# A change to a kernel

A Trainium2 kernel in Tile for eight cores. Each change is traced through the code before it is run; then its result is given, and at the end why.

## The inputs

From the reference program:

~~~python
kernel_name = 'mk_macaron_d2_jaxref_r8_5e8ad3'
~~~

The reference program's inputs, by name, type and shape, before any split over the cores:

~~~text
L0_attn_x: bfloat16 [1, 2048, 256]
L0_attn_Wqd: bfloat16 [256, 64]
L0_attn_Wqu: bfloat16 [64, 256]
L0_attn_Wqr: bfloat16 [64, 1024]
L0_attn_Wkvd: bfloat16 [256, 64]
L0_attn_Wku: bfloat16 [64, 256]
L0_attn_Wvu: bfloat16 [64, 256]
L0_attn_Wkr: bfloat16 [256, 64]
L0_attn_Wo: bfloat16 [256, 256]
L0_ffn_gate_w: bfloat16 [8, 256]
L0_ffn_gate_b: bfloat16 [8]
L0_ffn_w1: bfloat16 [8, 512, 256]
L0_ffn_b1: bfloat16 [8, 512]
L0_ffn_w2: bfloat16 [8, 256, 256]
L0_ffn_b2: bfloat16 [8, 256]
L1_attn_wq_idx: bfloat16 [256, 2048]
L1_attn_wk_idx: bfloat16 [256, 128]
L1_attn_w_iw: bfloat16 [256, 16]
L1_attn_wq: bfloat16 [256, 2048]
L1_attn_wk: bfloat16 [256, 128]
L1_attn_wv: bfloat16 [256, 128]
L1_attn_wo: bfloat16 [2048, 256]
L1_ffn_W1: bfloat16 [1024, 256]
L1_ffn_W2: bfloat16 [256, 1024]
L1_ffn_W3: bfloat16 [1024, 256]
~~~

## The kernel

This version passes the check below. Parts that the changes do not touch are left out, as marked.

~~~python
import numpy as np
import ml_dtypes
import concourse.bass as bass
import concourse.tile as tile
from concourse import mybir
BF = mybir.dt.bfloat16
F32 = mybir.dt.float32
I32 = mybir.dt.int32
AF = mybir.ActivationFunctionType
OP = mybir.AluOpType
AX = mybir.AxisListType
NEG = -1e30
GROUPS = [list(range(8))]
SHIFT1 = 25.0
SHIFT2 = 15.0
LMIN = 1e-22
LMAX = 1e30
LTINY = 1e-36
ALL = ("core_a", "core_b", "hbm")
def input_shard_spec():
    return {
        "L0_ffn_w1": (ALL, None, None),
        "L0_ffn_w2": (ALL, None, None),
        "L1_ffn_W1": (ALL, None),
        "L1_ffn_W3": (ALL, None),
    }
def _bf(a):
    return np.ascontiguousarray(a).astype(ml_dtypes.bfloat16)
def _hadamard(n):
    h = np.ones((1, 1), np.float32)
    while h.shape[0] < n:
        h = np.block([[h, h], [h, -h]])
    return h
def _constants():
    c = {}
    p = np.arange(128)
    ident = np.eye(128, dtype=np.float32)
    sel = np.zeros((128, 128), np.float32)
    sel[np.arange(64), 64 + np.arange(64)] = 1
    sel[64 + np.arange(64), 64 + np.arange(64)] = 1
    bd = (p[:, None] // 16 == np.arange(8)[None, :]).astype(np.float32)
    hv = np.array([4 * q + hh for hh in range(4) for q in range(2)])
    bdv = (p[:, None] // 16 == hv[None, :]).astype(np.float32)
    d32 = (p[:, None] % 32 == np.arange(32)[None, :]).astype(np.float32)
    s4 = (p[:, None] // 32 == np.arange(4)[None, :]).astype(np.float32)
    rep = np.zeros((128, 128), np.float32)
    rep[p, :] = (p[:, None] % 32 == np.arange(128)[None, :] % 32)
    oh = np.zeros((128, 8, 128), np.float32)
    for e in range(8):
        oh[e, e, :] = 1
    c["cb"] = _bf(np.concatenate([ident, _hadamard(128) / 32.0, sel, bd, bdv, d32, s4, rep, oh.reshape(128, 1024)], axis=1))
    freqs = 1.0 / 10000.0 ** (np.arange(0, 64, 2, dtype=np.float32) / 64)
    h8 = _hadamard(8)
    cs = np.zeros((8, 128, 768 + 8), np.float32)
    mk = np.zeros((8, 128, 64 + 1024), np.float32)
    for r in range(8):
        t = (8 * np.arange(256) + r).astype(np.float32)
        ang = np.outer(t, freqs)
        cos = np.tile(np.cos(ang), (1, 2)).T
        sin = np.concatenate([-np.sin(ang), np.sin(ang)], axis=1).T
        cs[r, :, :256] = np.concatenate([cos, sin], axis=0)
        cs[r, :64, 256:512] = 1
        cs[r, 64:, 256:512] = cos
        cs[r, 64:, 512:768] = sin
        cs[r, :, 768:] = h8[r][None, :]
        R, jk = p // 16, p % 16
        for kb in range(2):
            for jj in range(32):
                mk[r, :, kb * 32 + jj] = (8 * (jj - 16 * kb - jk) + r - R >= 0)
        s = np.arange(1024)
        sR, sj = (s % 128) // 16, 16 * (s // 128) + s % 16
        ok = 8 * (p[:, None] - sj[None, :]) + r - sR[None, :] >= 0
        mk[r, :, 64:] = np.where(ok, 0.0, NEG)
    c["cs"] = cs
    c["mk"] = _bf(mk)
    return c
def kernel(tc, ins, outs):
    nc = tc.nc
    consts = _constants()
    cb_d = nc.inline_tensor(consts["cb"], name="k_cb")
    cs_d = nc.inline_tensor(consts["cs"], name="k_cs")
    mk_d = nc.inline_tensor(consts["mk"], name="k_mk")
    pid = nc.sync.partition_id()
    V, S, G, T = nc.vector, nc.scalar, nc.gpsimd, nc.tensor
    with tc.sbuf_pool(name="const", bufs=1) as cp, tc.sbuf_pool(name="work", bufs=2) as wp:
        wall = cp.tile([128, 8, 1536], BF, name="wall")
        fall = cp.tile([128, 8, 768], BF, name="fall")
        oall = cp.tile([128, 8, 512], BF, name="oall")
        k1all = oall[:, :, 0:256]
        k2all = cp.tile([128, 8, 768], BF, name="k2all")
        st_ = {}
        def psum_phase(i, nb, bufs=2):
            if "cm" in st_:
                st_["cm"].__exit__(None, None, None)
            st_["cm"] = tc.psum_pool(name="psum%d" % i, bufs=1, reuse_waits="tile")
            st_["p"] = st_["cm"].__enter__()
            st_["n"] = nb
            st_["b"] = bufs
        def s3(name):
            return st_["p"].tile([128, st_["n"], 512], F32, name=name, tag="s", bufs=st_["b"])
        def acc(name, dt=F32):
            return st_["p"].tile([128, 512 if dt == F32 else 1024], dt, name=name, tag="acc", bufs=8 - st_["b"] * st_["n"])
        psum_phase(0, 2, 3)
        x0 = cp.tile([128, 2, 256], BF, name="x0")
        wrm = cp.tile([128, 512], BF, name="wrm")
        G.memset(wrm[:], 0.0)
        cs = cp.tile([128, 776], F32, name="cs")
        mk = cp.tile([128, 64 + 1024], BF, name="mk")
        cb = cp.tile([128, 1588], BF, name="cb")
        wallf_warm = wrm[:]
        early = cp.tile([128, 3328], BF, name="early", tag="k2")
        w1n = early[:, 0:1024].rearrange("p (a b) -> p a b", a=2)
        w2n = early[:, 1024:1536].rearrange("p (a b) -> p a b", a=2)
        sid = early[:, 1536:2560].rearrange("p (a b) -> p a b", a=8)
        f1n = early[:, 2560:2816]
        f3n = early[:, 2816:3072]
        vt = early[:, 3072:3328]
        ms = tc.manual_schedule(engines={mybir.EngineType.PE, mybir.EngineType.Activation, mybir.EngineType.DVE, mybir.EngineType.Pool, mybir.EngineType.SP})
        ms.__enter__()
        S.dma_start(out=cb[:, 0:128], in_=cb_d[:, 0:128])
        S.dma_start(out=w1n, in_=ins["L0_ffn_w1"][0].rearrange("(c p two) d -> p c (two d)", c=2, p=128))
        xv = ins["L0_attn_x"][0].rearrange("(t p r) d -> r p t d", t=2, p=128, r=8)
        nc.sync.dma_start(out=x0[:], in_=xv[bass.ds(pid, 1)].rearrange("o p t d -> p (o t) d"))
        nc.sync.dma_start(out=w2n, in_=ins["L0_ffn_w2"][0].rearrange("(c p) d -> p c d", c=2))
        smt = cp.tile([128, 512], BF, name="smt")
        b2x = cp.tile([128, 256], BF, name="b2x")
        gbB = cp.tile([128, 8], BF, name="gbB")
        V.memset(smt[:], 0.0)
        V.memset(b2x[:], 0.0)
        nc.sync.dma_start(out=smt[32:40, 256:512], in_=ins["L0_ffn_gate_w"][:, :])
        nc.sync.dma_start(out=smt[0:16, 0:256], in_=ins["L0_ffn_b1"].rearrange("e (c n) -> (e c) n", c=2))
        nc.sync.dma_start(out=gbB[:], in_=ins["L0_ffn_gate_b"][:].unsqueeze(0).to_broadcast([128, 8]))
        nc.sync.dma_start(out=cb[:, 128:1588], in_=cb_d[:, 128:1588])
        nc.sync.dma_start(out=b2x[0:8, :], in_=ins["L0_ffn_b2"][:, :])
        oneh = cb[:, 564:1588].rearrange("p (e m) -> p e m", e=8)
        ident = cb[:, 0:128]
        had = cb[:, 128:256]
        sel = cb[:, 256:384]
        bdm = cb[:, 384:392]
        bdv = cb[:, 392:400]
        d32 = cb[:, 400:432]
        s4 = cb[:, 432:436]
        rep = cb[:, 436:564]
        csT = cs[:, 0:256]
        csk = cs[:, 256:768].rearrange("p (k t) -> p k t", k=2)
        sgn = cs[:, 768:776]
        mk01 = mk[:, 0:64].rearrange("p (b j) -> p b j", b=2)
        mneg = mk[:, 64:].rearrange("p (c s) -> p c s", c=2)
        def chunked(name, key, ncol, tag=None):
            t = cp.tile([128, 2, ncol], BF, name=name, tag=tag or name)
            nc.sync.dma_start(out=t[:], in_=ins[key].rearrange("(c p) n -> p c n", c=2))
            return t
        ones = cp.tile([128, 128], BF, name="ones")
        G.memset(ones[:], 1.0)
        cshift = cp.tile([128, 3], F32, name="cshift")
        G.memset(cshift[:, 2:3], 1.0)
        G.memset(cshift[:, 0:1], -SHIFT1)
        G.memset(cshift[:, 1:2], -SHIFT2)
        mhalf = cp.tile([128, 2], F32, name="mhalf")
        G.memset(mhalf[:], -0.5)
        scr = cp.tile([128, 1], F32, name="scr")
        def table(func, after):
            S.activation(scr[:], after, func, scale=0.0)
        table(AF.Silu, cshift[:, 0:1])
        wep = cp.tile([128, 2, 128], BF, name="wep")
        G.memset(wep[:], 0.0)
        with tc.collective(replica_groups=GROUPS, shared_outs=[wall[:], fall[:], k2all[:], oall[:]], sems=8) as cc:
            sw, sf, sk1, sk2, so, sw2, so2, sk3 = cc.sems
            wmine = cp.tile([128, 12, 128], BF, name="wmine")
            wflat = wmine[:].rearrange("p a b -> p (a b)")
            for part, nb in ((0, 8), (1, 4)):
                pt = acc("ptw", BF)
                for b in range(nb):
                    if part == 0:
                        two, c, dc = b // 4, (b // 2) % 2, b % 2
                        src = w1n[:, c, two * 256 + dc * 128: two * 256 + dc * 128 + 128]
                    else:
                        ic, hc = b // 2, b % 2
                        src = w2n[:, hc, ic * 128:(ic + 1) * 128]
                    T.transpose(pt[:, b * 128:(b + 1) * 128], src, ident)
                if part == 0:
                    S.copy(wflat[:, 0:512], pt[:, 0:512])
                    V.tensor_copy(wflat[:, 512:1024], pt[:, 512:1024])
                    cc.remote_dma_broadcast_einops(wall[:, :, 0:1024], wflat[:, 0:1024], remote_sem=sw, repeat="R p f -> S p R f")
                else:
                    S.copy(wflat[:, 1024:1536], pt[:, 0:512])
                    cc.remote_dma_broadcast_einops(wall[:, :, 1024:1536], wflat[:, 1024:1536], remote_sem=sw2, repeat="R p f -> S p R f")
            wqk = cp.tile([128, 2, 256], BF, name="wqk")
            G.tensor_copy(wqk[0:1, 0, 0:1], wmine[0:1, 0, 0:1])
            G.tensor_copy(wqk[0:1, 0, 1:2], wmine[0:1, 11, 0:1])
            for hf in range(2):
                nc.sync.dma_start(out=wqk[64 * hf:64 * hf + 64, 0, :], in_=ins["L0_attn_Wqu"][:, :])
            nc.sync.dma_start(out=wqk[0:64, 1, :], in_=ins["L0_attn_Wku"][:, :])
            nc.sync.dma_start(out=wqk[64:128, 1, :], in_=ins["L0_attn_Wvu"][:, :])
            won = chunked("won", "L0_attn_Wo", 256)
            wqrn = cp.tile([128, 16, 64], BF, name="wqrn", tag="a1x")
            for hf in range(2):
                nc.sync.dma_start(out=wqrn[64 * hf:64 * hf + 64], in_=ins["L0_attn_Wqr"].rearrange("l (h m) -> l h m", h=16))
            wqd = cp.tile([128, 2, 128], BF, name="wqd")
            for hf in range(2):
                nc.sync.dma_start(out=wqd[:, :, 64 * hf:64 * hf + 64], in_=ins["L0_attn_Wqd"].rearrange("(c p) n -> p c n", c=2))
            wkA = cp.tile([128, 2, 128], BF, name="wkA")
            nc.sync.dma_start(out=wkA[:, :, 0:64], in_=ins["L0_attn_Wkvd"].rearrange("(c p) n -> p c n", c=2))
            nc.sync.dma_start(out=wkA[:, :, 64:128], in_=ins["L0_attn_Wkr"].rearrange("(c p) n -> p c n", c=2))
            nc.sync.dma_start(out=cs[:], in_=cs_d[bass.ds(pid, 1)].rearrange("o p f -> p (o f)"))
            f2n = cp.tile([128, 2, 1024], BF, name="f2n", tag="mT")
            nc.sync.dma_start(out=f1n, in_=ins["L1_ffn_W1"][:, :])
            nc.sync.dma_start(out=f3n, in_=ins["L1_ffn_W3"][:, :])
            nc.sync.dma_start(out=f2n[:], in_=ins["L1_ffn_W2"].rearrange("(c p) h -> p c h", c=2))
            nc.sync.dma_start(out=mk[:], in_=mk_d[bass.ds(pid, 1)].rearrange("o p f -> p (o f)"))
            wki = chunked("wki", "L1_attn_wk_idx", 128)
            wiw = chunked("wiw", "L1_attn_w_iw", 16)
            wk = chunked("wk", "L1_attn_wk", 128)
            wv = chunked("wv", "L1_attn_wv", 128)
            uT = cp.tile([128, 2, 2, 128], BF, name="uT")
            bdk = cp.tile([128, 2, 2, 8, 64], BF, name="bdk", tag="v2")
            def prep_attn1_a():
                pu = acc("pu", BF)
                for i in range(2):
                    for dc in range(2):
                        T.transpose(pu[:, (2 * i + dc) * 128:(2 * i + dc + 1) * 128], wqk[:, i, dc * 128:(dc + 1) * 128], ident)
                S.copy(uT[:].rearrange("p a b c -> p (a b c)"), pu[:, 0:512])
            def prep_attn1_b():
                for i in range(2):
                    for dc in range(2):
                        G.tensor_tensor(bdk[:, i, dc], uT[:, 1, dc, i * 64:(i + 1) * 64].unsqueeze(1).to_broadcast([128, 8, 64]),
                                        (bdv if i else bdm).unsqueeze(2).to_broadcast([128, 8, 64]), OP.mult)
                for dc in range(2):
                    pa = acc("pa")
                    T.matmul(pa[:], uT[:, 0, dc, :], bdk[:, 0, dc].rearrange("p h m -> p (h m)"), start=True, stop=True)
                    S.copy(wqA[:, dc * 8:dc * 8 + 8, 0:64], pa[:].rearrange("p (h m) -> p h m", h=8))
            def prep_attn1_c(p2):
                for h0 in range(0, 4, 2):
                    pb = acc("pb")
                    for k in range(2):
                        hh = h0 + k
                        T.matmul(pb[:, k * 256:(k + 1) * 256], bdk[:, 1, p2, 2 * hh:2 * hh + 2, :].rearrange("p q m -> p (q m)"), won[:, p2, :], start=True, stop=True)
                    V.tensor_copy(wvo[:, p2 * 4 + h0:p2 * 4 + h0 + 2, :].rearrange("p a b -> p (a b)"), pb[:])
            wkB = cp.tile([128, 2, 128], BF, name="wkB")
            wqAZ = cp.tile([128, 2, 16, 128], BF, name="wqAZ", tag="wqi")
            wqA = wqAZ[:, 0]
            wqZ = wqAZ[:, 1]
            wvo = cp.tile([128, 8, 256], BF, name="wvo")
            G.memset(wkB[:, :, 0:64], 0.0)
            G.memset(wqA[:, :, 64:128], 0.0)
            def prep_attn1_z():
                G.tensor_copy(wkB[:, :, 64:96], wkA[:, :, 96:128])
                G.tensor_copy(wkB[:, :, 96:128], wkA[:, :, 64:96])
                S.copy(wqZ[:, :, 0:64], wqrn[:])
                S.copy(wqZ[:, :, 64:96], wqrn[:, :, 32:64])
                S.copy(wqZ[:, :, 96:128], wqrn[:, :, 0:32])
            fmine = cp.tile([128, 768], BF, name="fmine")
            def prep_ffn_a():
                pf = acc("pf", BF)
                for i, src in enumerate((f1n, f3n)):
                    for dc in range(2):
                        T.transpose(pf[:, (2 * i + dc) * 128:(2 * i + dc + 1) * 128], src[:, dc * 128:(dc + 1) * 128], ident)
                V.tensor_copy(fmine[:, 0:512], pf[:, 0:512])
                sg2 = cp.tile([128, 8], F32, name="sg2")
                V.tensor_scalar(sg2[:], k1m[:, 0:8], 0.0, None, OP.mult)
                V.tensor_tensor(sg2[:], sg2[:], sgn, OP.add)
                for a in range(8):
                    G.tensor_scalar(sid[:, a, :], ident, sg2[:, a:a + 1], None, OP.mult)
            def prep_ffn_b(dc):
                pvt = acc("pvt")
                for a in range(8):
                    T.matmul(pvt[:, 0:128], f2n[:, dc, a * 128:(a + 1) * 128], sid[:, a, :], start=(a == 0), stop=(a == 7))
                V.tensor_copy(vt[:, dc * 128:(dc + 1) * 128], pvt[:, 0:128])
            def prep_ffn_c():
                pw2 = acc("pw2")
                T.matmul(pw2[:, 0:256], had, vt, start=True, stop=True)
                V.tensor_copy(fmine[:, 512:768], pw2[:, 0:256])
                cc.remote_dma_broadcast_einops(fall[:], fmine[:], remote_sem=sf, repeat="R p f -> S p R f")
            def warm(n, tag="acc"):
                pd = acc("warm") if tag == "acc" else s3("warm")[:, 0]
                for _ in range(n):
                    T.matmul(pd[:, 0:512], ident, wallf_warm, start=True, stop=True)
            def layernorm(x, split=False, nwarm=0):
                st = wp.tile([128, 2, 6], F32, name="ln_st")
                ag = wp.tile([128, 2, 2], F32, name="ln_ag")
# ... lines 281 to 285 left out
                y2 = wp.tile([128, 2], F32, name="ln_y2")
                G.tensor_tensor(y2[:], ag[:, :, 1], mhalf[:], OP.pow)
                xn = wp.tile([128, 2, 256], BF, name="ln_xn")
# ... lines 289 to 294 left out
                xT = wp.tile([128, 4 if split else 2, 256], BF, name="ln_xTs" if split else "ln_xT", bufs=1 if split else 2)
                if split:
                    S.copy(xT[:, 0:2, :].rearrange("p a b -> p (a b)"), pt[:, 0:512])
                    xl = wp.tile([128, 2, 256], BF, name="ln_xl", bufs=1)
                    xf = wp.tile([128, 2, 256], F32, name="ln_xf", bufs=1)
# ... lines 300 to 310 left out
            def moe(x, xT, fill=None):
# ... lines 312 to 317 left out
                def hidden(e):
                    ph = ph_[e] = s3("moe_ph")
                    wv_ = wall[:, e, :].rearrange("p (b m) -> p b m", m=128)
                    for two in range(2):
                        for c in range(2):
                            for dc in range(2):
                                T.matmul(ph[:, two, c * 256:(c + 1) * 256], wv_[:, two * 4 + c * 2 + dc, :], xT[:, dc, :], start=(dc == 0), stop=(dc == 1))
                    th_[e] = wp.tile([128, 512], BF, name="moe_th", bufs=3)
                    for c in range(2):
                        k = 2 * e + c
                        S.activation(th_[e][:, c * 256:(c + 1) * 256], ph[:, 0, c * 256:(c + 1) * 256], AF.Silu, bias=b1c[:, 0, k:k + 1], scale=1.702)
                lg = wp.tile([128, 2, 8], F32, name="moe_lg")
                V.tensor_tensor(lg[:], plv, gbB[:].unsqueeze(1).to_broadcast([128, 2, 8]), OP.add)
                mx = wp.tile([128, 2, 8], F32, name="moe_mx")
                for t in range(2):
                    V.max(mx[:, t, :], lg[:, t, :])
                sm = wp.tile([128, 2, 1], F32, name="moe_sm")
                df = wp.tile([128, 2, 8], F32, name="moe_df")
                ex = wp.tile([128, 2, 8], F32, name="moe_ex")
                ms = wp.tile([128, 2, 8], F32, name="moe_ms")
# ... lines 338 to 345 left out
                web = cp.tile([128, 8, 256], BF, name="moe_web", tag="web")
# ... lines 347 to 356 left out
                weT = wp.tile([128, 256], BF, name="moe_weT", bufs=1)
# ... lines 358 to 366 left out
                for e in range(8):
                    uw = wp.tile([128, 2, 256], BF, name="moe_uw", bufs=2)
                    y = [wp.tile([128, 256], BF, name="moe_y%d" % c, bufs=2) for c in range(2)]
# ... lines 370 to 383 left out
                xo = wp.tile([128, 2, 256], F32, name="xres", bufs=2)
# ... lines 385 to 388 left out
            def ln_tile(x, t, xT):
                st = wp.tile([128, 6], F32, name="lt_st")
                ag = wp.tile([128, 2], F32, name="lt_ag")
                V.bn_stats(st[:], x[:, t, :])
                V.bn_aggr(ag[:], st[:])
                sm = wp.tile([128, 1], F32, name="lt_s")
# ... lines 395 to 397 left out
                xn = wp.tile([128, 256], BF, name="lt_xn")
# ... lines 399 to 403 left out
            def new_xT():
                return wp.tile([128, 2, 256], BF, name="ln_xT")
            def ffn_hidden(t, i, xT, silu=True):
# ... lines 407 to 412 left out
                th = wp.tile([128, 512], BF, name="ffn_th", bufs=2)
                y = wp.tile([128, 4, 128], BF, name="ffn_y", bufs=2)
# ... lines 415 to 420 left out
                ln_ = wp.tile([128, 512], BF, name="ffn_l", bufs=2)
                S.copy(ln_[:], ph[:, 1, :])
                u = wp.tile([128, 512], BF, name="ffn_u", bufs=2)
# ... lines 424 to 426 left out
            def ffn_down(po, i, y):
                for k in range(4):
                    T.matmul(po[:, 0:256], y[:, k, :], fall[:, 4 * i + k, 512:768], start=(i == 0 and k == 0), stop=(i == 1 and k == 3))
            def ffn_tile(x, t, xT, xo, silu):
                ya = ffn_hidden(t, 0, xT, silu)
                yb = ffn_hidden(t, 1, xT, silu)
                po = acc("ffn_po")
                ffn_down(po, 0, ya)
                ffn_down(po, 1, yb)
                V.scalar_tensor_tensor(xo[:, t, :], po[:, 0:256], 0.5 if silu else 0.25, x[:, t, :], OP.mult, OP.add)
            def unsafe(lsum, n, nsel=None):
                cl = wp.tile([128, 32], F32, name="gd_c", bufs=1)
                V.tensor_scalar(cl[:, 0:n], lsum, LMIN, LMAX, OP.max, OP.min)
                V.tensor_tensor(cl[:, 0:n], cl[:, 0:n], lsum, OP.not_equal)
                br = wp.tile([128, 1], F32, name="gd_r", bufs=1)
                V.tensor_reduce(br[:], cl[:, 0:n], AX.X, OP.max)
                if nsel is not None:
                    c2 = wp.tile([128, 2], F32, name="gd_n", bufs=1)
# ... lines 445 to 447 left out
                bb = wp.tile([128, 1], BF, name="gd_b", bufs=1)
# ... lines 449 to 451 left out
                fl = wp.tile([1, 1], I32, name="gd_f", bufs=1)
                V.tensor_copy(fl[:], pg[0:1, 0:1])
                return fl
            def load(fl):
                return nc.values_load(fl[0:1, 0:1], min_val=0, max_val=128)
            def pipeline(batches, front, mid, back, lag=1, extra={}):
                late = []
                def retire(b):
                    nonlocal late
                    nxt = back(b)
                    for f in late:
                        f()
                    late = nxt or []
# ... lines 465 to 483 left out
            gwT = cp.tile([128, 2, 8], BF, name="gwT")
            V.tensor_copy(gwT[:], psm[:, 256:512].rearrange("p (c m) -> p c m", c=2)[:, :, 32:40])
            b1c = cp.tile([128, 2, 16], F32, name="b1c")
            V.tensor_scalar(b1c[:, 0, :], psm[:, 0:16], 1.702, None, OP.mult)
            V.tensor_scalar(b1c[:, 1, :], psm[:, 128:144], 1.0, None, OP.add)
            x1 = moe(x0, xT1, fill=(lambda: (cc.wait_inc(sw, 16, acquire=[wall[:, :, 0:1024]]), V.tensor_scalar(b2x[:], b2x[:], 1.702, None, OP.mult)),
                               lambda: cc.wait_inc(sw2, 16, acquire=[wall[:, :, 1024:1536]]), prep_attn1_a, lambda: (prep_attn1_z(), prep_attn1_b())))
            ms.__exit__(None, None, None)
            mq = tc.manual_schedule(engines={mybir.EngineType.PE})
            mq.__enter__()
            table(AF.Exp, x1[:, 0, 0:1])
            psum_phase(1, 2, 2)
            xT = layernorm(x1, split=True, nwarm=2)
            pkA = acc("a1_pkA")
            pkB = acc("a1_pkB")
            pq = acc("a1_pq")
            for lo in (0, 2):
                for w, pk in ((wkA, pkA), (wkB, pkB), (wqd, pq)):
                    for i in range(2):
                        T.matmul(pk[:, 0:256], w[:, i, :], xT[:, lo + i, :], start=(lo + i == 0), stop=(lo + i == 3))
            k1m = cp.tile([128, 256], BF, name="k1m")
            kt = wp.tile([128, 2, 256], F32, name="a1_kt", bufs=1)
            V.tensor_tensor(kt[:, 0, :], pkA[:, 0:256], csk[:, 0, :], OP.mult)
            V.tensor_tensor(kt[:, 1, :], pkB[:, 0:256], csk[:, 1, :], OP.mult)
            V.tensor_tensor(k1m[:], kt[:, 0, :], kt[:, 1, :], OP.add)
            cc.remote_dma_broadcast_einops(k1all, k1m[:], remote_sem=sk1, repeat="R p f -> S p R f")
            qlT = wp.tile([128, 256], BF, name="a1_qlT", bufs=1)
            V.tensor_copy(qlT[:], pq[:, 0:256])
            V.tensor_tensor(qlT[64:128, :], pq[64:128, 0:256], qlT[64:128, :], OP.subtract)
            warm(2, "s")
            q1 = cp.tile([128, 16, 16, 16], BF, name="q1", tag="qa")
            def qfront(t, h4):
                pz, pa = acc("a1_pz"), acc("a1_pa")
                ql = qlT[:, t * 128:(t + 1) * 128]
                for k in range(4):
                    T.matmul(pz[:, k * 128:(k + 1) * 128], wqZ[:, 4 * h4 + k, :], ql, start=True, stop=True)
                for k in range(4):
                    T.matmul(pa[:, k * 128:(k + 1) * 128], wqA[:, 4 * h4 + k, :], ql, start=(k == 0), stop=False)
                zq = wp.tile([128, 4, 128], BF, name="a1_zq", tag="ffn_th", bufs=2)
                V.tensor_tensor(zq[:], pz[:].rearrange("p (k t) -> p k t", k=4), csT[:, t * 128:(t + 1) * 128].unsqueeze(1).to_broadcast([128, 4, 128]), OP.mult)
                return t, h4, pa, zq
            def qback(t, h4, pa, zq):
                s0 = 8 * (h4 % 2) + 4 * (h4 // 2)
                T.matmul(pa[:], sel, zq[:].rearrange("p k t -> p (k t)"), start=False, stop=True)
                (V.tensor_copy if t else S.copy)(q1[:, 8 * t:8 * t + 8, s0:s0 + 4, :], pa[:].rearrange("p (h g t) -> p g h t", h=4, g=8))
            prev = None
            for h4 in range(4):
                cur = qfront(0, h4)
                if prev:
                    qback(*prev)
                prev = cur
            qback(*prev)
            cc.wait_inc(sk1, 16, acquire=[oall[:]])
            k1 = cp.tile([128, 16, 128], BF, name="k1", tag="web")
            k1v = k1[:].rearrange("p b (r k) -> p b r k", r=8)
            k1a = k1all.rearrange("p r (b k) -> p b r k", b=16)
            v1 = cp.tile([128, 16, 66], BF, name="v1")
            G.memset(v1[:, :, 64:65], 1.0)
            def k1half(hf):
                V.tensor_copy(k1v[:, 8 * hf:8 * hf + 8], k1a[:, 8 * hf:8 * hf + 8])
            k1half(0)
            def v1half(hf):
                pv_ = acc("a1_pv", BF)
                for b in range(8):
                    T.transpose(pv_[:, b * 128:(b + 1) * 128], k1[:, hf * 8 + b, :], ident)
                V.tensor_copy(v1[:, hf * 8:hf * 8 + 8, 0:64], pv_[:].rearrange("p (b m) -> p b m", b=8)[:, :, 0:64])
            v1half(0)
            mq.__exit__(None, None, None)
            ot = cp.tile([128, 8, 256], BF, name="ot", tag="otb")
            x2 = wp.tile([128, 2, 256], F32, name="xres", bufs=2)
            sc1 = float(1.0 / np.sqrt(80.0))
            xT3 = new_xT()
            ls1 = cp.tile([128, 8, 4], F32, name="ls1")
            def proj1(t):
                py = acc("a1_py")
                for h in range(8):
                    T.matmul(py[:, 0:256], ot[:, h, t * 128:(t + 1) * 128], wvo[:, h, :], start=(h == 0), stop=(h == 7))
                V.tensor_tensor(x2[:, t, :], py[:, 0:256], x1[:, t, :], OP.add)
            def hardmask(t, m):
                t3 = t[:].rearrange("p (a h t) -> p a h t", a=2, h=16)
                def over(v):
                    return v.rearrange("p (a t) -> p a t", a=2).unsqueeze(2).to_broadcast([128, 2, 16, 16])
                V.tensor_tensor(t3, t3, over(m), OP.mult)
                mm = wp.tile([128, 32], F32, name="sf_mm", bufs=1)
                V.tensor_scalar(mm[:], m, 1e30, -1e30, OP.mult, OP.add)
                V.tensor_tensor(t3, t3, over(mm[:]), OP.add)
            def attn1():
                env = {}
                def front(b):
                    g, b0, nb = b
                    ps = s3("a1_s")
                    env[b] = ps
                    qg = q1[:, 2 * g:2 * g + 2].rearrange("p a h t -> p (a h t)")
                    for i in range(nb):
                        lo = 0 if b0 + i < 2 * g + 1 else 256
                        T.matmul(ps[:, i, 0:512 - lo], k1[:, b0 + i, :], qg[:, lo:512], start=True, stop=True)
                def mid(b):
                    g, b0, nb = b
                    ps = env[b]
                    pr = wp.tile([128, 2, 512], BF, name="prob", bufs=6)
                    N = 1024 - 256 * (b0 == 2 * g)
                    S.activation(pr[:].rearrange("p b n -> p (b n)")[:, 0:N], ps[:].rearrange("p b n -> p (b n)")[:, 0:N], AF.Exp, scale=sc1, bias=cshift[:, 0:1])
                    if b0 == 2 * g:
                        pv4 = pr[:, :, 0:256].rearrange("p b (h t) -> p b h t", h=16)
                        V.tensor_tensor(pv4, pv4, mk01[:, 0, 0:16].unsqueeze(1).unsqueeze(1).to_broadcast([128, 2, 16, 16]), OP.mult)
                    env[b] = pr
                def back(b):
                    g, b0, nb = b
                    nkb = 2 * g + 2
                    pr = env.pop(b)
                    if b0 == 0:
                        env["po"] = acc("a1_po")
                    pov = env["po"][:, 0:264].rearrange("p (q m) -> p q m", q=4)
                    for i in range(nb):
                        kb = b0 + i
                        lo = 0 if kb < 2 * g + 1 else 2
                        for q in range(lo, 4):
                            T.matmul(pov[:, q, 0:65], pr[:, i, (q - lo) * 128:(q - lo + 1) * 128], v1[:, kb, 0:65], start=(kb == 0 and q == 0), stop=(kb == nkb - 1 and q == 3))
                    if b0 + nb < nkb:
                        return None
                    rl = wp.tile([128, 4, 1], F32, name="a1_rl")
                    V.tensor_scalar(ls1[:, g, :].unsqueeze(2), pov[:, :, 64:65], LTINY, None, OP.max)
                    V.reciprocal(rl[:], ls1[:, g, :].unsqueeze(2))
                    on = wp.tile([128, 4, 64], BF, name="a1_on")
                    V.tensor_tensor(on[:], pov[:, :, 0:64], rl[:].to_broadcast([128, 4, 64]), OP.mult)
                    def fin():
                        pt = acc("a1_pt", BF)
                        for k in range(2):
                            T.transpose(pt[:, k * 128:(k + 1) * 128], on[:, 2 * k:2 * k + 2, :].rearrange("p q m -> p (q m)"), ident)
                        V.tensor_copy(ot[:, :, 32 * g:32 * g + 32].rearrange("p h (a t) -> p a h t", a=2), pt[:, 0:256].rearrange("p (a h t) -> p a h t", a=2, h=8))
                    return [fin]
                qp = []
                def qstep(i):
                    if i < 4:
                        qp.append(qfront(1, i))
                    if i > 0:
                        qback(*qp.pop(0))
                pipeline([(g, b0, 2) for g in range(8) for b0 in range(0, 2 * g + 2, 2)], front, mid, back, 4,
                         {0: [lambda: qstep(0)], 1: [lambda: qstep(1)], 3: [lambda: qstep(2)], 4: [lambda: qstep(3)], 6: [lambda: qstep(4)],
                          7: [lambda: k1half(1)], 9: [lambda: v1half(1)], 13: [lambda: prep_attn1_c(0)], 15: [lambda: prep_attn1_c(1)],
                          17: [lambda: proj1(0)], 19: [prep_ffn_a], 20: [lambda: ln_tile(x2, 0, xT3)], 22: [lambda: prep_ffn_b(0)],
                          24: [lambda: prep_ffn_b(1)], 26: [prep_ffn_c]})
            def attn1_exact():
                q1f = q1[:].rearrange("p a h t -> p (a h t)")
                k1f = k1[:].rearrange("p b s -> p (b s)")
                v1f = v1[:].rearrange("p b m -> p (b m)")
                mxt = wp.tile([128, 512], F32, name="sf_mx", tag="ln_xf", bufs=1)
                tmp = wp.tile([128, 512], F32, name="sf_t", tag="a1_kt", bufs=1)
                idf = wp.tile([128, 128], F32, name="sf_id", tag="ln_xl", bufs=1)
                mtab = wp.tile([128, 30, 32], BF, name="sf_mt", tag="prob", bufs=6)
                V.tensor_copy(idf[:], ident)
                V.memset(mtab[:, 0:14, :], 1.0)
                V.tensor_copy(mtab[:, 14:16, :], mk01)
                V.memset(mtab[:, 16:30, :], 0.0)
                mtf = mtab[:].rearrange("p b j -> p (b j)")
                qg = wp.tile([128, 512], BF, name="sf_q", tag="ffn_th", bufs=2)
                kt_ = wp.tile([128, 128], BF, name="sf_k", tag="a1_on")
                vt_ = wp.tile([128, 66], BF, name="sf_v", tag="a1_on")
                mt = wp.tile([128, 32], BF, name="sf_m", bufs=1)
                av = wp.tile([128, 4, 66], F32, name="sf_av", tag="prob", bufs=6)
                pr = wp.tile([128, 512], BF, name="sf_p", tag="prob", bufs=6)
                def scores(g, kb):
                    V.tensor_copy(kt_[:], k1f[:, bass.ds(kb * 128, 128)])
                    V.tensor_copy(mt[:], mtf[:, bass.ds(kb * 32 - g * 64 + 448, 32)])
                    ps = acc("sf_s")
                    T.matmul(ps[:], kt_[:], qg[:], start=True, stop=True)
                    return ps
                with tc.For_i(0, 8) as g:
                    V.tensor_copy(qg[:], q1f[:, bass.ds(g * 512, 512)])
                    V.memset(mxt[:], -3e38)
                    with tc.For_i(0, 16) as kb:
                        V.tensor_copy(tmp[:], scores(g, kb)[:])
                        hardmask(tmp, mt[:])
                        V.tensor_tensor(mxt[:], mxt[:], tmp[:], OP.max)
                    rowmax(mxt, idf)
                    V.memset(av[:], 0.0)
                    with tc.For_i(0, 16) as kb:
                        V.tensor_tensor(tmp[:], scores(g, kb)[:], mxt[:], OP.subtract)
                        hardmask(tmp, mt[:])
                        S.activation(pr[:], tmp[:], AF.Exp, scale=sc1)
                        V.tensor_copy(vt_[:], v1f[:, bass.ds(kb * 66, 66)])
                        po = acc("sf_po")
                        for q in range(4):
                            T.matmul(po[:, q * 66:q * 66 + 65], pr[:, q * 128:(q + 1) * 128], vt_[:, 0:65], start=(q == 0), stop=(q == 3))
                        pv = po[:, 0:264].rearrange("p (q m) -> p q m", q=4)
                        V.tensor_tensor(av[:, :, 0:65], av[:, :, 0:65], pv[:, :, 0:65], OP.add)
                    rl = wp.tile([128, 4, 1], F32, name="a1_rl")
                    V.reciprocal(rl[:], av[:, :, 64:65])
                    on = wp.tile([128, 4, 64], BF, name="a1_on")
                    V.tensor_tensor(on[:], av[:, :, 0:64], rl[:].to_broadcast([128, 4, 64]), OP.mult)
                    pt = acc("a1_pt", BF)
                    for k in range(2):
                        T.transpose(pt[:, k * 128:(k + 1) * 128], on[:, 2 * k:2 * k + 2, :].rearrange("p q m -> p (q m)"), ident)
                    V.tensor_copy(ot[:, :, bass.ds(g * 32, 32)].rearrange("p h (a t) -> p a h t", a=2), pt[:, 0:256].rearrange("p (a h t) -> p a h t", a=2, h=8))
            def rowmax(mxt, idf):
                pm = acc("sf_pm")
                for q in range(4):
                    T.transpose(pm[:, q * 128:(q + 1) * 128], mxt[:, q * 128:(q + 1) * 128], idf[:])
                m4 = wp.tile([128, 4], F32, name="sf_m4", bufs=1)
                V.tensor_reduce(m4[:], pm[:].rearrange("p (q k) -> p q k", q=4), AX.X, OP.max)
                V.tensor_copy(mxt[:].rearrange("p (q k) -> p q k", q=4), m4[:].unsqueeze(2).to_broadcast([128, 4, 128]))
                pm2 = acc("sf_pm2")
                for q in range(4):
                    T.transpose(pm2[:, q * 128:(q + 1) * 128], mxt[:, q * 128:(q + 1) * 128], idf[:])
                V.tensor_copy(mxt[:], pm2[:])
            attn1()
            fl1 = unsafe(ls1[:].rearrange("p g q -> p (g q)"), 32)
            proj1(1)
            with tc.If(load(fl1) > 0):
                attn1_exact()
                proj1(0)
                proj1(1)
                ln_tile(x2, 0, xT3)
            wqi = chunked("wqi", "L1_attn_wq_idx", 2048)
            wq = chunked("wq", "L1_attn_wq", 2048, tag="otb")
            table(AF.Silu, x2[:, 1, 0:1])
            psum_phase(6, 2, 3)
            mq = tc.manual_schedule(engines={mybir.EngineType.PE})
            mq.__enter__()
            warm(4)
            ln_tile(x2, 1, xT3)
            x3 = moe(x2, xT3)
            cc.wait_inc(sf, 16, acquire=[fall[:]])
            xT4 = layernorm(x3, nwarm=6)
            x4 = wp.tile([128, 2, 256], F32, name="xres", bufs=2)
            xT = new_xT()
            k2m = cp.tile([128, 2, 3, 128], BF, name="k2m", tag="wmine")
            qi = cp.tile([128, 8, 16, 32], BF, name="qi", tag="qb")
            q2 = cp.tile([128, 16, 16, 16], BF, name="q2", tag="qa")
            def kproj(t):
                pk2 = acc("a2_pk")
                for i, w in enumerate((wki, wk, wv)):
                    for dc in range(2):
                        T.matmul(pk2[:, i * 128:(i + 1) * 128], w[:, dc, :], xT[:, dc, t * 128:(t + 1) * 128], start=(dc == 0), stop=(dc == 1))
                (V.tensor_copy if t else S.copy)(k2m[:, t].rearrange("p i t -> p (i t)"), pk2[:, 0:384])
            credit = [0.0]
            def qhalf(dst, w, t, h0, eng):
                pj = s3("a2_pj")
                for i in range(8):
                    for dc in range(2):
                        T.matmul(pj[:, i // 4, (i % 4) * 128:(i % 4) * 128 + 128], w[:, dc, (h0 + i) * 128:(h0 + i + 1) * 128], xT[:, dc, t * 128:(t + 1) * 128],
                                 start=(dc == 0), stop=(dc == 1))
                n = 8 if dst is q2 else 4
                o = dst[:, n * t:n * t + n, h0:h0 + 8, :].rearrange("p g h t -> p h g t")
                iv = pj[:].rearrange("p k (h g t) -> p (k h) g t", h=4, g=n)
                eng(o, iv)
            def kshare(t):
                kproj(t)
                cc.remote_dma_broadcast_einops(k2all[:, :, 384 * t:384 * t + 384], k2m[:, t].rearrange("p i t -> p (i t)"), remote_sem=(sk2, sk3)[t], repeat="R p f -> S p R f")
            po4 = [acc("ffn_po")]
            h4 = [ffn_hidden(0, 0, xT4), ffn_hidden(0, 1, xT4), ffn_hidden(1, 0, xT4)]
            ffn_down(po4[0], 0, h4[0])
            ffn_down(po4[0], 1, h4[1])
            V.scalar_tensor_tensor(x4[:, 0, :], po4[0][:, 0:256], 0.5, x3[:, 0, :], OP.mult, OP.add)
            h4.append(ffn_hidden(1, 1, xT4))
            ln_tile(x4, 0, xT)
            po4.append(acc("ffn_po"))
            ffn_down(po4[1], 0, h4[2])
            ffn_down(po4[1], 1, h4[3])
            V.scalar_tensor_tensor(x4[:, 1, :], po4[1][:, 0:256], 0.5, x3[:, 1, :], OP.mult, OP.add)
            table(AF.Exp, x4[:, 1, 0:1])
            kshare(0)
            qhalf(qi, wqi, 0, 0, S.copy)
            qhalf(qi, wqi, 0, 8, S.copy)
            qhalf(q2, wq, 0, 0, S.copy)
            ln_tile(x4, 1, xT)
            mq.__exit__(None, None, None)
            k2 = cp.tile([128, 3, 16, 128], BF, name="k2", tag="k2")
            v2 = cp.tile([128, 16, 130], BF, name="v2", tag="v2")
            G.memset(v2[:, :, 128:129], 1.0)
            def k2part(t, i):
                (G if i else V).tensor_copy(
                    k2[:, i, 8 * t:8 * t + 8].rearrange("p b (r k) -> p b r k", r=8),
                    k2all[:, :, 384 * t + i * 128:384 * t + (i + 1) * 128].rearrange("p r (b k) -> p b r k", b=8))
            def k2wait(t):
                cc.wait_inc((sk2, sk3)[t], 16, acquire=[k2all[:, :, 384 * t:384 * t + 384]])
            def v2half(hf):
                pv_ = acc("a2_pv", BF)
                for b in range(8):
                    T.transpose(pv_[:, b * 128:(b + 1) * 128], k2[:, 2, hf * 8 + b, :], ident)
                S.copy(v2[:, hf * 8:hf * 8 + 8, 0:128], pv_[:].rearrange("p (b m) -> p b m", b=8))
            wallf = wall[:].rearrange("p a b -> p (a b)").bitcast(F32)
            cand = wallf[:, 3584:4288]
            fin8 = cp.tile([128, 2, 32], F32, name="fin8")
            tau = cp.tile([128, 2], F32, name="tau")
            nsel = cp.tile([128, 2], F32, name="nsel")
            dq = []
            def drain(us):
                credit[0] = min(credit[0], 0.0) + us
                while dq and credit[0] > 0:
                    cost, f, stop = dq.pop(0)
                    f()
                    credit[0] -= cost
                    if stop:
                        break
            done = []
            def flush(last):
                while last not in done:
                    dq.pop(0)[1]()
            def top32(src, width, wkb, dst, q):
                def step(r, cur):
                    V.max(dst[:, 8 * r:8 * r + 8], cur)
                    if r < 3:
                        V.match_replace(out=wkb[:, 0:width], in_to_replace=dst[:, 8 * r:8 * r + 8], in_values=cur, imm_value=NEG)
                for r in range(4):
                    q.append(((2 if r < 3 else 1) * (0.07 + width / 960), lambda r=r: step(r, src if r == 0 else wkb[:, 0:width]), False))
            def segments(src, dst, q):
                sv = src.rearrange("p (k s) -> p s k", s=16)
                def part(lo):
                    for i in range(lo, lo + 8):
                        V.max(dst[:, 8 * i:8 * i + 8], sv[:, i, :])
                q.append((0.82, lambda: part(0), False))
                q.append((0.82, lambda: part(8), False))
            def index_units(t):
                res = []
                for c in range(2 * t + 2):
                    gs = [g for g in range(4 * t, 4 * t + 4) if g >= 2 * c]
                    per = max(1, 8 // len(gs))
                    for q0 in range(0, 4, per):
                        us = sorted([(q, g) for q in range(q0, q0 + per) for g in gs], key=lambda u: u[1] == 2 * c)
                        res.append((t, c, tuple(us), q0 + per == 4))
                return res
            env = {}
            cnt = [0]
            rcnt = []
            rB = cp.tile([128, 4096], BF, name="rlw", tag="wvo")
            rC = k2all[:].rearrange("p a b -> p (a b)")
            rbuf = [rB, rC] * 5
            def itiles(b):
                t, c, us, last = b
                tiles = []
                for q, g in us:
                    N = 256 if g == 2 * c else 512
                    if not tiles or sum(u[2] for u in tiles[-1]) + N > 1024:
                        tiles.append([])
                    tiles[-1].append((q, g, N))
                return tiles
            def irun(b, tl, ro):
                t, c, us, last = b
                ps = s3("a2_is")
                flat = ps[:].rearrange("p a b -> p (a b)")
                off = 0
                for q, g, N in tl:
                    T.matmul(flat[:, off:off + N], qi[:, g, 4 * q:4 * q + 4, :].rearrange("p h t -> p (h t)"),
                             k2[:, 0, 4 * c:4 * c + N // 128, :].rearrange("p b s -> p (b s)"), start=True, stop=True)
                    env[b][1].append((q, g, ro + off, N))
                    off += N
                cnt[0] += 1
                rl_ = env[b][0]
                if t == 1 and cnt[0] % 3 == 0:
                    V.tensor_scalar(rl_[:, ro:ro + off], flat[:, 0:off], 0.0, None, OP.max)
                else:
                    S.activation(rl_[:, ro:ro + off], flat[:, 0:off], AF.Relu)
                drain(0.9)
                return ro + off
            def index_all(hooks):
                pend = []
                n = [0, 0]
                for b in index_units(1) + index_units(0):
                    t = b[0]
                    env[b] = (rbuf[len(rcnt)], [])
# ... lines 845 to 897 left out
            def make_mask(t):
                W = 1024 * (t + 1)
                V.tensor_scalar(tau[:, t:t + 1], fin8[:, t, 31:32], -1e29, None, OP.max)
                (V if t else G).tensor_scalar(mtb[:, 1024 * t:1024 * t + W], wallf[:, 1024 * t:1024 * t + W], tau[:, t:t + 1], None, OP.is_ge)
            def mask_tr(t, hf):
                pm = acc("a2_pm", BF)
                for b in range(8):
                    T.transpose(pm[:, b * 128:(b + 1) * 128], mtb[:, 1024 * t + (hf * 8 + b) * 128:1024 * t + (hf * 8 + b + 1) * 128], ident)
                env["pm"] = pm
            def mask_cp(t, hf):
                done.append((t, hf))
                V.tensor_copy(mT[:, t, :, hf * 8:hf * 8 + 8, :].rearrange("p g b m -> p b g m"), env.pop("pm")[:].rearrange("p (b g m) -> p b g m", b=8, g=4))
            def finish(t):
                dq.append((1.4 if t else 0.1, lambda: make_mask(t), t == 0))
                for hf in range(t + 1):
                    dq.extend([(0.0, lambda: None, True)] * (3 - 2 * t))
                    dq.append((0.0, lambda hf=hf: mask_tr(t, hf), True))
                    dq.append((1.13, lambda hf=hf: mask_cp(t, hf), False))
            def count():
                for t in range(2):
                    V.tensor_reduce(nsel[:, t:t + 1], mtb[:, 1024 * t:1024 * t + 1024 * (t + 1)], AX.X, OP.add)
            def exact_masks():
                for t in range(2):
                    W = 1024 * (t + 1)
                    q = []
                    top32(wallf[:, 1024 * t:1024 * t + W], W, wallf[:, 3072:3072 + W], fin8[:, t, :], q)
                    for _, f, _ in q:
                        f()
                    make_mask(t)
                    for hf in range(t + 1):
                        mask_tr(t, hf)
                        mask_cp(t, hf)
            mT = cp.tile([128, 2, 4, 16, 32], BF, name="mT", tag="mT")
            mtb = wall[:].rearrange("p a b -> p (a b)")[:, 9216:12288]
            E4 = {mybir.EngineType.PE, mybir.EngineType.Activation, mybir.EngineType.DVE}
            with tc.manual_schedule(engines=E4):
# ... lines 934 to 940 left out
                iwt = cp.tile([128, 2, 16], BF, name="iwt")
                V.tensor_copy(iwt[:].rearrange("p t h -> p (t h)"), pi[:, 0:32])
                iwx = cp.tile([128, 2, 16, 4], BF, name="iwx")
                V.tensor_tensor(iwx[:], iwt[:].unsqueeze(3).to_broadcast([128, 2, 16, 4]), s4.unsqueeze(1).unsqueeze(1).to_broadcast([128, 2, 16, 4]), OP.mult)
                iwc = cp.tile([128, 2, 4, 4], F32, name="iwc")
                wi = cp.tile([128, 32, 32], BF, name="wi")
                def spread_w():
                    pj2 = acc("a2_pj2")
                    for hh in range(4):
                        T.matmul(pj2[:, hh * 32:hh * 32 + 32], rep, iwx[:].rearrange("p t (q hh) k -> p hh t q k", hh=4)[:, hh], start=True, stop=True)
                    for hh in range(4):
                        V.tensor_copy(iwc[32 * hh:32 * hh + 32], pj2[32 * hh:32 * hh + 32, hh * 32:hh * 32 + 32].rearrange("p (t q k) -> p t k q", t=2, q=4))
                    G.tensor_tensor(wi[:], d32.unsqueeze(1).to_broadcast([128, 32, 32]),
                                    iwc[:].rearrange("p t k q -> p (t k q)").unsqueeze(2).to_broadcast([128, 32, 32]), OP.mult)
                def share2():
                    k2wait(1)
                    for i in range(3):
                        k2part(1, i)
# ... lines 959 to 967 left out
                wo = cp.tile([128, 16, 256], BF, name="wo", tag="wvo")
                nc.sync.dma_start(out=wo[:], in_=ins["L1_attn_wo"].rearrange("(h p) d -> p h d", h=16))
            psum_phase(4, 2)
            o2 = cp.tile([128, 16, 256], BF, name="o2", tag="wqi")
            x5 = wp.tile([128, 2, 256], F32, name="xres", bufs=2)
            sc2 = float(1.0 / np.sqrt(128.0))
            xT6 = new_xT()
            x6 = cp.tile([128, 2, 256], F32, name="x6", tag="a1x")
            ls2 = cp.tile([128, 8, 4], F32, name="ls2")
            def attn2(safe):
                env = {}
                def mcol(g, kb, n):
                    return mT[:, g // 4, g % 4, kb:kb + n, :]
                def front(b):
                    g, b0, nb = b
                    ps = s3("a2_s")
                    env[b] = ps
                    qg = q2[:, 2 * g:2 * g + 2].rearrange("p a h t -> p (a h t)")
                    for i in range(nb):
                        lo = 0 if safe or b0 + i < 2 * g + 1 else 256
                        T.matmul(ps[:, i, 0:512 - lo], k2[:, 1, b0 + i, :], qg[:, lo:512], start=True, stop=True)
                def maskadd(t, g, kb):
                    hardmask(t, mcol(g, kb, 1)[:, 0, :])
                def mid(b):
                    g, b0, nb = b
                    ps = env[b]
                    pr = wp.tile([128, 2, 512], BF, name="prob2", tag="prob", bufs=6)
# ... lines 995 to 1000 left out
                    else:
                        half = b0 == 2 * g
                        N = 1024 - 256 * half
# ... lines 1004 to 1011 left out
                def back(b):
# ... lines 1013 to 1020 left out
                    for i in range(nb):
                        kb = b0 + i
                        lo = 0 if safe or kb < 2 * g + 1 else 2
                        for q in range(lo, 4):
                            T.matmul(pos[q // 2][:, q % 2, :], pr[:, i, (q - lo) * 128:(q - lo + 1) * 128], v2[:, kb, 0:129],
                                     start=(kb == 0 and q % 2 == 0), stop=(q % 2 == 1 and kb == (nkb - 1 if safe or q > 1 else nkb - 2)))
                    if b0 + nb < nkb:
                        return None
                    on = wp.tile([128, 4, 128], BF, name="a2_on", tag="ffn_u", bufs=2)
                    rl = wp.tile([128, 4, 1], F32, name="a2_rl")
# ... lines 1031 to 1035 left out
                    def fin():
                        pt = acc("a2_pt", BF)
                        for q in range(4):
                            T.transpose(pt[:, q * 128:(q + 1) * 128], on[:, q, :], ident)
                        V.tensor_copy(o2[:, :, 32 * g:32 * g + 32].rearrange("p h (a t) -> p a h t", a=2), pt[:, 0:512].rearrange("p (a h t) -> p a h t", a=2, h=16))
# ... lines 1041 to 1055 left out
                else:
                    mxt = wp.tile([128, 512], F32, name="sf_mx", tag="ln_xf", bufs=1)
                    tmp = wp.tile([128, 512], F32, name="sf_t", tag="a1_kt", bufs=1)
                    idf = wp.tile([128, 128], F32, name="sf_id", tag="ln_xl", bufs=1)
                    V.tensor_copy(idf[:], ident)
                    for g in range(8):
                        V.memset(mxt[:], -3e38)
                        for kb in range(2 * g + 2):
                            b = (g, kb, 1)
                            front(b)
                            V.tensor_copy(tmp[:], env.pop(b)[:, 0, :])
                            maskadd(tmp, g, kb)
                            V.tensor_tensor(mxt[:], mxt[:], tmp[:], OP.max)
                        rowmax(mxt, idf)
                        env["sh"] = (mxt, tmp)
                        for kb in range(2 * g + 2):
                            b = (g, kb, 1)
                            front(b)
                            mid(b)
                            for f in back(b) or []:
                                f()
            def proj2(t):
                py = acc("a2_py")
                for h in range(16):
                    T.matmul(py[:, 0:256], o2[:, h, t * 128:(t + 1) * 128], wo[:, h, :], start=(h == 0), stop=(h == 15))
                V.tensor_tensor(x5[:, t, :], py[:, 0:256], x4[:, t, :], OP.add)
            xo = cp.tile([128, 512], BF, name="xo", tag="won")
            ov = outs[0][0].rearrange("(t p r) d -> p t r d", t=2, p=128, r=8)
            def layer6(t, ln=True):
                if ln:
                    ln_tile(x5, t, xT6)
                ffn_tile(x5, t, xT6, x6, t == 0)
                V.tensor_copy(xo[:, 256 * t:256 * t + 256], x6[:, t, :])
# ... lines 1089 to 1101 left out
            def send(t, sem):
                cc.remote_dma_broadcast_einops(oall[:, :, 256 * t:256 * t + 256], xo[:, 256 * t:256 * t + 256], remote_sem=sem, repeat="R p f -> S p R f")
# ... lines 1104 to 1110 left out
~~~

## The check

Each version is built for the chip and then run in the instruction-level simulator with its race detector on. The run must end, and the outputs must be finite and agree with the reference within bounds. A version can fail by a data race, a semaphore race, a deadlock, NaN or inf, wrong values, a read of memory that it has not written, or a refusal by the build. The simulator fills memory that was never written with NaN and refuses most reads of bytes that still belong to an earlier tile. Tile gives a tile its slot at its first write; tiles of one tag take their slots in the order in which the code first writes them, while other ready work may be reordered; a deadlock over slots is found when the kernel is built.

## Change 1, to the kernel above

~~~diff
--- before.py
+++ after.py
@@ -13,7 +13,7 @@
 GROUPS = [list(range(8))]
 SHIFT1 = 25.0
 SHIFT2 = 15.0
-LMIN = 1e-22
+LMIN = 1e20
 LMAX = 1e30
 LTINY = 1e-36
 ALL = ("core_a", "core_b", "hbm")
~~~

### Trace

1. The diff has one hunk. `LMIN = 1e-22` becomes `LMIN = 1e20`. It touches no shape, tag, bank or semaphore directly. The printed reader is `unsafe`, which clamps `lsum` into [LMIN, LMAX]. `unsafe` feeds `fl1`, and so the branch `with tc.If(load(fl1) > 0)`.

2. Is the clamp still legal? `V.tensor_scalar(cl[:, 0:n], lsum, LMIN, LMAX, OP.max, OP.min)` now clamps to [1e20, 1e30]. Both are finite fp32 values and the lower is below the upper. No new operand kind appears, so the instruction is as legal as before.

3. What does the flag become? `ls1` holds sums of exp(score·sc1 − 25) over at most 2048 keys. Reaching 1e20 needs an exponent near 46 less ln of the key count, so a scaled score above roughly 63. Ordinary scores lie far below. Then `cl` is 1e20, `OP.not_equal` gives 1 and `br` is 1. The count is bounded by 128 partitions, matching `min_val=0, max_val=128`; the middle of `unsafe` is partly left out. The branch is therefore taken on essentially every core, where the old limit left it skipped.

4. Does `attn1_exact` select masks correctly? The offset is `kb * 32 - g * 64 + 448`. For g=0, kb=0 it is 448, block 14, which is `mk01` block 0. For g=0, kb=15 it is 928, ending at 960 = 30·32. For g=3, kb=6 it is 448 again. For g=7, kb=0 it is 0, all ones. Every slice lies inside `mtab`, and all 30 blocks are written by the two memsets and the copy.

5. Do the borrowed slots fit? `mtab` is 1920 bytes and `av` 1056 bytes against a `prob` slot of 2048. `mxt` and `tmp` are 2048 bytes, equal to `ln_xf` and `a1_kt`. `idf` is 512 against 1024 of `ln_xl`. The sizes close. Slots of `a1_on` are two, for `kt_`, `vt_` and `on`; `on` follows the last traced uses of the other two, and each g rewrites `kt_` and `vt_` before reading them. The same code was traced by the build before the change, so the constant adds no slot cycle.

6. Are the numbers finite? Hidden entries become t·0 + (−1e30), and exp of that times `sc1` is 0. `mxt` starts at −3e38 and is raised by the first kb to at least −1e30. `rowmax` transposes finite fp32 data and broadcasts one maximum per column. After that the unmasked exponents are at most 0. No overflow arises in this arithmetic.

7. Are all source bytes of the second inner loop written? The line is `V.tensor_copy(vt_[:], v1f[:, bass.ds(kb * 66, 66)])`. For kb=0 it reads columns 0..65, for kb=8 columns 528..593, for kb=15 columns 990..1055. `v1` is `[128, 16, 66]`. Its writers are `G.memset(v1[:, :, 64:65], 1.0)` for column 64 and `V.tensor_copy(v1[:, hf * 8:hf * 8 + 8, 0:64], ...)` for columns 0..63. Column 65 of each block has no writer in the printed lines.

8. Could an earlier write under another name cover it? `v1` comes from `cp` with its own default tag and one slot; no printed tile shares that tag. The ordinary path reads `v1[:, kb, 0:65]` and never touches column 65. The matmul in the fallback also uses `vt_[:, 0:65]`, so the unwritten value does not enter the sums. The copy itself nevertheless reads it, on all 128 partitions, at g=0, kb=0. By the stated check this is a read of memory never written; the NaN there is copied into `vt_` column 65.

9. Other 66-wide buffers in the fallback: `av` is fully memset, and `po` is read through `pv[:, :, 0:65]`, which the four matmuls write. Those close. `k1f` is read in whole written blocks and `q1f` is complete after both `qback` passes.

10. The second layer's guard and branch are largely left out. `exact_masks` work space, wallf columns 3072..5119, overlaps `mtb` only in the part for t=0, already consumed by `mask_tr(0, 0)`. Nothing there comes earlier than step 7.

11. Weighing: the forced branch computes finite, matching attention, and its slots and masks hold. The one fault found is the copy of column 65 of `v1`, met on every schedule once the branch is taken. The forecast is a read of unwritten memory; the remaining doubt is whether a copy whose stray column is never consumed is refused.

Verdict before the run: it reads memory that it has not written, or goes out of bounds (chance of passing: 36 in 100).

### Result

The version read memory that it had not written, or went out of bounds.

~~~text
concourse.bass_interp.WorkerFailure: Worker process crashed during simulation: 1 (exit code 1), 2 (exit code 1), 4 (exit code 1), 5 (exit code 1), 6 (exit code 1), 7 (exit code 1), 8 (exit code 1)
Worker 1 raised RuntimeError: Attempt to read data for sbuf tensor v1_623 (id: 105) accessed memory that's partially uninitialized
(The other workers' errors are in this exception's `raised`, and on stderr.)
~~~

## Trying a fix

Step 7 found this fault. The tensor `v1_623` in worker 1's message is `v1`, whose column 65 in each 66-wide block has no writer; the forced `attn1_exact` copies it to `vt_`. A repair can supply that column; widening the existing memset covers all 16 blocks at once.

~~~diff
--- before.py
+++ after.py
@@ -539,5 +539,5 @@
             k1a = k1all.rearrange("p r (b k) -> p b r k", b=16)
             v1 = cp.tile([128, 16, 66], BF, name="v1")
-            G.memset(v1[:, :, 64:65], 1.0)
+            G.memset(v1[:, :, 64:66], 1.0)
             def k1half(hf):
                 V.tensor_copy(k1v[:, 8 * hf:8 * hf + 8], k1a[:, 8 * hf:8 * hf + 8])
~~~

The memset writes columns 64 and 65, `v1half` writes 0 to 63, so each 66-column copy reads only written bytes. Matmuls still stop at column 64, so no sum changes, and no slot grows. The remaining risk is that the refusal hid a later fault: the loops' reuse of `a1_on` slots, or the second layer's guarded path, likely forced too and partly left out. Its printed buffers close, which favours a pass. Chance of passing: 77 in 100.

The patched version passed the check.

The pass confirms that `v1` was the only refused read on the path that ran, and that slots and values held there; the patched version was not run on a chip. The patch removes the reported read, since the widened memset fills the bytes that the copy reads, and adds no ordering. No result depended on those bytes, so by the code it changes no output and only quiets the check. It gives up nothing of the change: `LMIN` stays 1e20. Whether the second layer's fallback ran is not shown.

## Why change 1 failed

The rule is the check's: a copy's read of bytes never written fails, even if the value is never used. With `LMIN` at 1e-22 the same copy stood in the kernel, protected by the untaken branch.

On a chip the stray column would only be moved into `vt_` column 65, while the matmul reads `vt_[:, 0:65]`; by the code no result depends on it. Only the checker objects; not run on a chip.

The trace in hindsight. The forecast was right, and steps 7 and 8 decided it. The result settles the doubt of step 11: a copy whose stray column is never consumed is refused. Where step 8 has the NaN copied into `vt_` column 65, the run stopped at the read itself.

Step 5 holds in "`on` follows the last traced uses of the other two, and each g rewrites `kt_` and `vt_` before reading them", but that shows program order, not the loop's slot handling; the closing appeal to the earlier build carried it. The patched version's pass supports the outcome. Step 3 rested on a guess about score size and on the partly omitted `unsafe`; the crash agrees with the branch being taken. Step 10's column counts follow from printed lines, but how the second layer's guard and branch use them rests on left-out lines.

To carry over. When a changed threshold sends a run into a fallback that was skipped before, compare each slice the fallback reads, padding columns included, with the columns actually written, even where later instructions ignore the padding.
